# Masked multi-head graph attention, then three graph convolutions with layer norms

A Trainium2 kernel in raw Bass, and a series of changes to it. Each change is traced through the code, then its result is given.

For each of eight graphs the kernel projects the 3000 nodes, splits the query and key projections into three bf16 parts through a scratch tensor, and computes masked attention for four heads. It works in six chunks of 500 query nodes: region `k` computes the row maxima, masks and shifts of chunk `k` while it forms exponents and weighted values of chunk `k - 1`. The tensor engine multiplies and transposes, the vector engine does maxima, masking and normalisation, the scalar engine does `Exp` and empties PSUM, GPSIMD builds the masks and an fp8 adjacency in `AT`, and the sync queue issues the DMAs. A residual layer norm, three graph-convolution layers over `AT` and a second layer norm follow, with most of their arrays laid over the mask buffer `MT` through `work`. Hand-written counting semaphores order the engines.

## The inputs

The reference program's inputs, by name, type and shape:

~~~text
x: float32 [8, 3000, 64]
adj: float32 [8, 3000, 3000]
L0_gnn_kernel: float32 [4, 64, 16]
L0_gnn_attention_kernel: float32 [4, 64, 16]
L0_gnn_attention_kernel_2: float32 [4, 64, 16]
L0_gnn_bias: float32 [1, 1, 4, 16]
L1_gnn_Wm0: float32 [64, 64]
L1_gnn_Ws0: float32 [64, 64]
L1_gnn_b0: float32 [64]
L1_gnn_Wm1: float32 [64, 64]
L1_gnn_Ws1: float32 [64, 64]
L1_gnn_b1: float32 [64]
L1_gnn_Wm2: float32 [64, 64]
L1_gnn_Ws2: float32 [64, 64]
L1_gnn_b2: float32 [64]
~~~

## The kernel

This version passes the check below.

~~~python
from contextlib import ExitStack
import concourse.bass as bass
from concourse import mybir
F32 = mybir.dt.float32
BF16 = mybir.dt.bfloat16
FP8 = mybir.dt.float8e4
U8 = mybir.dt.uint8
ALU = mybir.AluOpType
ACT = mybir.ActivationFunctionType
AX = mybir.AxisListType
B, N, F = 8, 3000, 64
H, D = 4, 16
HD = H * D
P = 125
T = N // P
CT = 4
C = CT * P
NC = N // C
PIECE = 2 * C
NJ = N // PIECE
BPP = PIECE // P
LAYERS = 3
PAIRS = H // 2
KS = 6 * D
KX = KS + 2
V = D + 1
UNITS = CT * NJ * H
assert UNITS == T * PAIRS
PIECES = CT * NJ
LAG = 3
BIG = 2.0 ** 35
ONE8 = 56.0
EPS = 1e-5
NEG = -3.0e38
PART_S = (0, 0, 1, 1, 0, 2)
PART_O = (0, 1, 0, 1, 2, 0)
def region_plan():
    plan = [(4 * p + 1, "mask", p) for p in range(PIECES)]
    plan += [(12 * t + 14, "shift", t) for t in range(CT)]
    return sorted(plan)
PLAN = region_plan()
MISC_A, MISC_B = len(PLAN), 1
MISC_GRAPH = NC * (MISC_A + MISC_B)
TURN_OF = {(kind, i): n for n, (_, kind, i) in enumerate(PLAN)}
def build(nc, x, adj, kernel, att1, att2, bias, wm, ws, bb, out):
    scratch = nc.dram_tensor("scratch", (3, 2 * HD, N), BF16, kind="Internal").ap()
    with ExitStack() as ctx:
        def sb(name, shape, dt):
            return ctx.enter_context(nc.sbuf_tensor(name, shape, dt))
        def psum(name, shape, dt):
            return ctx.enter_context(nc.psum_tensor(name, shape, dt))
        def sem(name):
            return ctx.enter_context(nc.semaphore(name))
        AT = sb("AT", [P, T, N], U8)
        MT = sb("MT", [P, 2, T, C], BF16)
        FO = sb("FO", [KX, H, N], BF16)
        FS = sb("FS", [KS, 3, H, C], BF16)
        FQ = sb("FQ", [KX, 2, H, C], BF16)
        A32 = sb("A32", [P, 2, PIECE], F32)
        M16 = sb("M16", [P, 3, PIECE], BF16)
        E = sb("E", [128, 4, PIECE], F32)
        VA = sb("VA", [P, T, H, V], F32)
        OT = sb("OT", [128, C], F32)
        ON = sb("ON", [P, CT, H, V], F32)
        H0 = sb("H0", [P, T, HD], F32)
        ident = sb("ident", [128, 128], F32)
        ident16 = sb("ident16", [128, 128], BF16)
        cm = sb("cm", [P, H, NJ], F32)
        mx = sb("mx", [P, H], F32)
        sh = sb("sh", [P, H], F32)
        sh2 = sb("sh2", [P, H], F32)
        shift = sb("shift", [P, H, 2], BF16)
        den = sb("den", [P, CT, H], F32)
        rden = sb("rden", [P, CT, H], F32)
        wqk = sb("wqk", [F, 2 * HD], F32)
        wv = sb("wv", [F, HD], F32)
        biasb = sb("biasb", [P, HD], F32)
        HT = sb("HT", [F + 1, N], F32)
        W3 = sb("W3", [F + 1, LAYERS, 2 * F], F32)
        floor = sb("floor", [P, LAYERS], F32)
        mean = sb("mean", [P, T], F32)
        var = sb("var", [P, T], F32)
        std = sb("std", [P, T], F32)
        rstd = sb("rstd", [P, T], F32)
        work = MT[:, :, :, :].rearrange("p a t c -> p (a t c)").bitcast(F32)
        TF = T * F
        X = work[:, 0:TF].rearrange("p (t f) -> p t f", f=F)
        HC = work[:, TF:2 * TF].rearrange("p (t f) -> p t f", f=F)
        SELF = work[:, 2 * TF:3 * TF].rearrange("p (t f) -> p t f", f=F)
        TMP = work[:, 3 * TF:4 * TF].rearrange("p (t f) -> p t f", f=F)
        M3 = work[:, 4 * TF:4 * TF + T * 3 * F // 2].bitcast(BF16).rearrange("p (t c) -> p t c", c=3 * F)
        assert 4 * TF + T * 3 * F // 2 <= T * C
        free = E[:, :, :].rearrange("p s c -> p (s c)")
        xin = free[0:P, 0:2 * CT * F].rearrange("p (s t f) -> p s t f", s=2, f=F)
        at = 2 * CT * F
        xT = free[0:F, at:at + 2 * C].rearrange("p (s c) -> p s c", s=2)
        at += 2 * C
        rest = free[:, at:at + C]
        at += C
        parts = free[:, at:at + 3 * C].bitcast(BF16).rearrange("p (s a c) -> p s a c", s=2, a=3)
        assert at + 3 * C <= 4 * PIECE and 2 * HD == 128
        pA = psum("pA", [128, 2, 512], F32)
        pB = psum("pB", [128, 2, 2, 512], F32)
        pO = psum("pO", [128, 512], F32)
        misc = psum("misc", [128, 512], F32)
        misc16 = misc[:, :].bitcast(BF16).rearrange("p (b c) -> p b c", c=128)
        pAcc = pB[:, :, :, :].rearrange("p a b c -> p (a b) c")
        w_loaded = sem("w_loaded")
        consts = sem("consts")
        ident_step = sem("ident_step")
        w_turned = sem("w_turned")
        w_placed = sem("w_placed")
        x_in = [sem("x_in0"), sem("x_in1")]
        x_turned = sem("x_turned")
        x_sb = sem("x_sb")
        proj_full = sem("proj_full")
        val_full = sem("val_full")
        high_done = sem("high_done")
        val_done = sem("val_done")
        rest_done = sem("rest_done")
        mid_done = sem("mid_done")
        parts_done = sem("parts_done")
        scr_out = [sem("scr_out0"), sem("scr_out1")]
        fo_in = sem("fo_in")
        fs_in = sem("fs_in")
        a_in = [sem("a_in0"), sem("a_in1")]
        m16_ready = sem("m16_ready")
        fq_ready = sem("fq_ready")
        sn_full = sem("sn_full")
        max_done = sem("max_done")
        stat = sem("stat")
        shift_done = sem("shift_done")
        misc_full = sem("misc_full")
        misc_done = sem("misc_done")
        at_done = sem("at_done")
        sm_full = sem("sm_full")
        relu_done = sem("relu_done")
        sx_full = sem("sx_full")
        exp_done = sem("exp_done")
        pv_done = sem("pv_done")
        ot_done = sem("ot_done")
        fin = sem("fin")
        x_res = sem("x_res")
        ln = sem("ln")
        std_done = sem("std_done")
        x1_done = sem("x1_done")
        hc_ready = sem("hc_ready")
        ht_full = sem("ht_full")
        ht_done = sem("ht_done")
        wx_full = sem("wx_full")
        self_done = sem("self_done")
        m3_step = sem("m3_step")
        m3_done = sem("m3_done")
        acc_full = sem("acc_full")
        acc_done = sem("acc_done")
        add_done = sem("add_done")
        y_done = sem("y_done")
        y_out = sem("y_out")
        passed = sem("passed")
        x_v = x.rearrange("b (t p) f -> b p t f", p=P)
        out_v = out.rearrange("b (t p) f -> b p t f", p=P)
        adj_v = adj.rearrange("b (t p) (j c) -> b t j p c", p=P, c=PIECE)
        scr_v = scratch.rearrange("a p n -> p a n")
        id_p = ident[0:P, 0:P]
        id16 = ident16[0:P, 0:P]
        def banks(ap):
            return ap.rearrange("p (a c) -> p a c", a=2)
        def chunks(b, k):
            return b * NC + k
        def turns(b, k):
            if isinstance(k, int) and k == 0:
                return b * MISC_GRAPH
            return b * MISC_GRAPH + k * (MISC_A + MISC_B) - MISC_B
        N_CONST = 7
        def apart(eng):
            eng.sem_inc(passed, 1)
        block = ctx.enter_context(nc.Block())
        @block.sync
        def _(sp):
            for dst, src in ((wqk[:, 0:HD], att1), (wqk[:, HD:2 * HD], att2), (wv[:, :], kernel)):
                sp.dma_start(dst.rearrange("f (h d) -> f h d", h=H), src.rearrange("h f d -> f h d")
                             ).then_inc(w_loaded, 16)
            sp.dma_start(biasb[:, :], bias.rearrange("a b h d -> (a b h d)").partition_broadcast(P)
                         ).then_inc(w_loaded, 16)
            for l in range(LAYERS):
                sp.dma_start(SELF[0:F, l, :], ws[l]).then_inc(w_loaded, 16)
                sp.dma_start(TMP[0:F, l, :], wm[l]).then_inc(w_loaded, 16)
            sp.wait_ge(consts, N_CONST)
            for l in range(LAYERS):
                sp.dma_start(W3[F:F + 1, l, 0:F], bb[l].unsqueeze(0)).then_inc(w_loaded, 16)
            def load_x(b, c):
                if c >= 2:
                    sp.wait_ge(x_turned, chunks(b, c) - 1)
                    apart(sp)
                sp.dma_start(xin[:, c % 2, :, :], x_v[b, :, CT * c:CT * c + CT, :]
                             ).then_inc(x_in[c % 2], 16)
            def load_queries(k, slot):
                for g in range(6):
                    sp.dma_start(FS[D * g:D * g + D, slot, :, :],
                                 scratch[PART_S[g], 0:HD, bass.ds(k * C, C)].rearrange(
                                     "(h d) n -> d h n", h=H)).then_inc(fs_in, 16)
            def load_rows(b, k):
                for p in range(PIECES):
                    sp.wait_ge(m16_ready, chunks(b, k) * PIECES + p + 1)
                    apart(sp)
                    sp.dma_start(A32[:, p % 2, :], adj_v[b, k * CT + p // NJ, p % NJ]
                                 ).then_inc(a_in[p % 2], 16)
            with sp.Fori(0, B) as b:
                sp.wait_ge(y_done, b + 1)
                apart(sp)
                load_x(b, 0)
                load_x(b, 1)
                for c in range(NC):
                    sp.wait_ge(parts_done, chunks(b, c) + 1)
                    apart(sp)
                    sp.dma_start(scr_v[:, :, C * c:C * c + C], parts[:, c % 2, :, :]
                                 ).then_inc(scr_out[c % 2], 16)
                    if c + 2 < NC:
                        load_x(b, c + 2)
                for s in scr_out:
                    sp.wait_ge(s, (b + 1) * (16 * NC // 2))
                apart(sp)
                for g in range(6):
                    sp.dma_start(FO[D * g:D * g + D, :, :],
                                 scratch[PART_O[g], HD:2 * HD, :].rearrange("(h d) n -> d h n", h=H)
                                 ).then_inc(fo_in, 16)
                load_queries(0, 0)
                load_rows(b, 0)
                load_queries(1, 1)
                with sp.Fori(1, NC - 1) as k:
                    load_rows(b, k)
                    load_queries(k + 1, (k + 1) % 3)
                load_rows(b, NC - 1)
                sp.wait_ge(relu_done, (b + 1) * (NC * UNITS))
                apart(sp)
                sp.wait_ge(at_done, (b + 1) * T)
                apart(sp)
                sp.dma_start(X, x_v[b]).then_inc(x_res, 16)
                sp.wait_ge(y_done, b + 2)
                apart(sp)
                sp.dma_start(out_v[b], HC).then_inc(y_out, 16)
                sp.wait_ge(y_out, (b + 1) * 16)
                apart(sp)
        @block.tensor
        def _(pe):
            mm = nc.tensor.matmul
            pe.wait_ge(ident_step, 3)
            pe.wait_ge(w_loaded, 16 * (4 + 3 * LAYERS))
            for l in range(LAYERS):
                for o, w in ((0, SELF), (F, TMP)):
                    last = nc.tensor.transpose(pA[0:F, 0, 2 * F * l + o:2 * F * l + o + F], w[0:F, l, :],
                                               ident[0:F, 0:F])
            last.then_inc(w_turned, 1)
            pe.wait_ge(w_placed, 1)
            def prologue(b):
                for c in range(NC + 1):
                    if c < NC:
                        pe.wait_ge(x_in[c % 2], (b * (NC // 2) + c // 2 + 1) * 16)
                        if c >= 2:
                            pe.wait_ge(x_sb, chunks(b, c) - 1)
                        apart(pe)
                        for t in range(CT):
                            last = nc.tensor.transpose(pA[0:F, c % 2, P * t:P * t + P], xin[:, c % 2, t, :],
                                                       id_p)
                        last.then_inc(x_turned, 1)
                    if c >= 1:
                        d = c - 1
                        pe.wait_ge(x_sb, chunks(b, d) + 1)
                        if d >= 2:
                            pe.wait_ge(rest_done, chunks(b, d) - 1)
                            pe.wait_ge(val_done, chunks(b, d) - 1)
                        mm(pB[:, 0, d % 2, 0:C], wqk[:, :], xT[:, d % 2, :], start=True, stop=True
                           ).then_inc(proj_full, 1)
                        for t in range(CT):
                            last = mm(pB[0:P, 1, d % 2, F * t:F * t + F], xT[:, d % 2, P * t:P * t + P],
                                      wv[:, :], start=True, stop=True)
                        last.then_inc(val_full, 1)
            def scores_a(b, k, u):
                t, j, h = u // (NJ * H), u // H % NJ, u % H
                if u == 0:
                    pe.wait_ge(fs_in, (chunks(b, k) + 1) * 96)
                pe.wait_ge(max_done, chunks(b, k) * UNITS + u + 1)
                for a in range(2):
                    last = mm(pA[0:P, a, 0:C], FS[:, k % 3, h, P * t:P * t + P],
                              FO[0:KS, h, PIECE * j + C * a:PIECE * j + C * a + C], start=True, stop=True)
                last.then_inc(sn_full, 1)
            def turn(b, k, kind, i):
                n = turns(b, k) + TURN_OF[kind, i]
                pe.wait_ge(misc_done, n + 1)
                if kind == "mask":
                    pe.wait_ge(m16_ready, chunks(b, k) * PIECES + i + 3)
                    for s in range(BPP):
                        last = nc.tensor.transpose(misc16[0:P, s, 0:P], M16[:, i % 3, P * s:P * s + P], id16)
                else:
                    pe.wait_ge(shift_done, chunks(b, k) * CT + i + 1)
                    for h in range(H):
                        last = nc.tensor.transpose(misc16[KS:KX, h, 0:P], shift[:, h, :], id16)
                last.then_inc(misc_full, 1)
            def scores_b(b, k, u):
                i, pair = u // PAIRS, u % PAIRS
                pe.wait_ge(exp_done, chunks(b, k) * UNITS + u + 1)
                for a in range(2):
                    h = 2 * pair + a
                    last = mm(pB[0:P, u % 2, a, 0:C], FO[0:KS, h, P * i:P * i + P], FS[:, k % 3, h, :],
                              start=True, stop=True)
                last.then_inc(sm_full, 1)
            def exponent_b(b, k, u):
                i, pair = u // PAIRS, u % PAIRS
                if u == 0:
                    pe.wait_ge(fq_ready, chunks(b, k) + 1)
                    pe.wait_ge(misc_done, turns(b, k + 1) + 1)
                pe.wait_ge(relu_done, chunks(b, k) * UNITS + u + 1)
                for a in range(2):
                    h = 2 * pair + a
                    last = mm(pB[0:P, u % 2, a, 0:C], FO[0:KX, h, P * i:P * i + P], FQ[:, k % 2, h, :],
                              start=False, stop=True, skip_group_check=True)
                last.then_inc(sx_full, 1)
            def values_b(b, k, i):
                pe.wait_ge(exp_done, chunks(b, k) * UNITS + 2 * i + 4)
                for h in range(H):
                    last = mm(pO[32 * h:32 * h + V, 0:C], VA[:, i, h, :],
                              E[0:P, (2 * i + h // 2) % 4, C * (h % 2):C * (h % 2) + C],
                              start=(i == 0), stop=(i == T - 1))
                last.then_inc(pv_done, 1)
            def region(b, k, a, bb_):
                lag = LAG if a and bb_ else 0
                plan = list(PLAN) if a else []
                for s in range(UNITS + (4 if bb_ else 0)):
                    if bb_ and s < UNITS:
                        scores_b(b, k - 1, s)
                    if a and 0 <= s - lag < UNITS:
                        scores_a(b, k, s - lag)
                    if bb_ and 1 <= s <= UNITS:
                        exponent_b(b, k - 1, s - 1)
                    if bb_ and s >= 4 and s % 2 == 0:
                        values_b(b, k - 1, (s - 4) // 2)
                    while plan and plan[0][0] == s - lag:
                        turn(b, k, *plan.pop(0)[1:])
                for _, kind, i in plan:
                    turn(b, k, kind, i)
                if bb_:
                    pe.wait_ge(ot_done, (chunks(b, k - 1) + 1) * H)
                    n = turns(b, k) + (MISC_A if a else 0)
                    pe.wait_ge(misc_done, n + 1)
                    apart(pe)
                    for t in range(CT):
                        last = nc.tensor.transpose(misc[0:P, 128 * t:128 * t + 128], OT[:, P * t:P * t + P],
                                                   ident[:, :])
                    last.then_inc(misc_full, 1)
            wx = (pO, misc)
            def layer(b, l):
                n = b * LAYERS + l
                pe.wait_ge(hc_ready, b * (LAYERS + 1) + l + 1)
                for g in range(NC + 1):
                    if g < NC:
                        if g >= 2:
                            pe.wait_ge(ht_done, n * NC + g - 1)
                        apart(pe)
                        for t in range(CT):
                            last = nc.tensor.transpose(pA[0:F, g % 2, P * t:P * t + P], HC[:, CT * g + t, :],
                                                       id_p)
                        last.then_inc(ht_full, 1)
                    if g >= 1:
                        d = g - 1
                        pe.wait_ge(ht_done, n * NC + d + 1)
                        if d >= 2:
                            pe.wait_ge(m3_done, n * NC + d - 1)
                            pe.wait_ge(self_done, n * NC + d - 1)
                        for t in range(CT):
                            q = C * d + P * t
                            last = mm(wx[d % 2][0:P, 2 * F * t:2 * F * t + 2 * F], HT[:, q:q + P],
                                      W3[:, l, :], start=True, stop=True)
                        last.then_inc(wx_full, 1)
                pe.wait_ge(m3_done, (n + 1) * NC)
                apart(pe)
                for t in range(T):
                    if t % 2 == 0 and t >= 8:
                        pe.wait_ge(acc_done, n * (T // 2) + t // 2 - 3)
                        apart(pe)
                    for i in range(T):
                        last = mm(pAcc[0:P, t // 2 % 4, 3 * F * (t % 2):3 * F * (t % 2) + 3 * F],
                                  AT[:, i, P * t:P * t + P].bitcast(FP8), M3[:, i, :],
                                  start=(i == 0), stop=(i == T - 1))
                    if t % 2:
                        last.then_inc(acc_full, 1)
            with pe.Fori(0, B) as b:
                prologue(b)
                pe.wait_ge(fo_in, (b + 1) * 96)
                region(b, 0, True, False)
                with pe.Fori(1, NC) as k:
                    region(b, k, True, True)
                region(b, NC, False, True)
                with pe.Fori(0, LAYERS) as l:
                    layer(b, l)
        @block.vector
        def _(dve):
            v = nc.vector
            v.memset(FO[KS:KX, :, :], 1.0).then_inc(consts, 1)
            v.memset(VA[:, :, :, :], 1.0).then_inc(consts, 1)
            v.memset(OT[:, :], 0.0).then_inc(consts, 1)
            v.memset(W3[:, :, :], 0.0).then_inc(consts, 1)
            v.memset(HT[F:F + 1, :], 1.0).then_inc(consts, 1)
            v.memset(floor[:, 0:LAYERS - 1], 0.0).then_inc(consts, 1)
            v.memset(floor[:, LAYERS - 1:LAYERS], NEG).then_inc(consts, 1)
            dve.sem_inc(max_done, 1)
            dve.sem_inc(y_done, 1)
            dve.sem_inc(exp_done, 2)
            dve.sem_inc(misc_done, 1)
            dve.sem_inc(m16_ready, 2)
            dve.wait_ge(consts, N_CONST)
            def prologue(b):
                for c in range(NC):
                    n = chunks(b, c) + 1
                    dve.wait_ge(high_done, n)
                    if c >= 1:
                        dve.wait_ge(parts_done, n - 1)
                    v.tensor_tensor(rest, pB[:, 0, c % 2, 0:C], parts[:, c % 2, 0, :], ALU.subtract
                                    ).then_inc(rest_done, 1)
                    dve.wait_ge(rest_done, n)
                    v.tensor_copy(parts[:, c % 2, 1, :], rest).then_inc(mid_done, 1)
                    dve.wait_ge(mid_done, n)
                    v.tensor_tensor(parts[:, c % 2, 2, :], rest, parts[:, c % 2, 1, :], ALU.subtract
                                    ).then_inc(parts_done, 1)
            def maximum_a(b, k, u):
                p, h = u // H, u % H
                if h == 0:
                    dve.wait_ge(m16_ready, chunks(b, k) * PIECES + p + 3)
                dve.wait_ge(sn_full, chunks(b, k) * UNITS + u + 1)
                apart(dve)
                v.tensor_tensor_reduce(pA[0:P, :, 0:C], pA[0:P, :, 0:C], banks(M16[:, p % 3, :]), 1.0, NEG,
                                       ALU.add, ALU.max, cm[:, h, p % NJ:p % NJ + 1]).then_inc(max_done, 1)
            def shifts_a(b, k, t):
                n = (chunks(b, k) * CT + t) * 4
                dve.wait_ge(max_done, chunks(b, k) * UNITS + (t + 1) * NJ * H + 1)
                v.tensor_reduce(mx[:, :], cm[:, :, :], AX.X, ALU.max).then_inc(stat, 1)
                dve.wait_ge(stat, n + 1)
                v.tensor_scalar(sh2[:, :], mx[:, :], -1.25, None, ALU.mult).then_inc(stat, 1)
                dve.wait_ge(stat, n + 2)
                v.scalar_tensor_tensor(out=sh[:, :], in0=mx[:, :], scalar=-0.25, op0=ALU.mult,
                                       in1=sh2[:, :], op1=ALU.min).then_inc(stat, 1)
                dve.wait_ge(stat, n + 3)
                v.tensor_copy(shift[:, :, 0], sh[:, :]).then_inc(stat, 1)
                dve.wait_ge(stat, n + 4)
                v.tensor_tensor(shift[:, :, 1], sh[:, :], shift[:, :, 0], ALU.subtract
                                ).then_inc(shift_done, 1)
            def relu_b(b, k, u):
                if u == 0:
                    dve.wait_ge(misc_done, turns(b, k + 1) + 1)
                dve.wait_ge(sm_full, chunks(b, k) * UNITS + u + 1)
                i = u // PAIRS
                v.scalar_tensor_tensor(out=pB[0:P, u % 2, :, 0:C], in0=pB[0:P, u % 2, :, 0:C], scalar=0.0,
                                       op0=ALU.max, in1=MT[:, k % 2, i, :].unsqueeze(1).broadcast_to([P, 2, C]),
                                       op1=ALU.add).then_inc(relu_done, 1)
            def finish_b(b, k, n):
                f = chunks(b, k) * 5
                h0 = H0[:, bass.ds(k * CT, CT), :]
                h04 = h0.rearrange("p t (h d) -> p t h d", h=H)
                dve.wait_ge(misc_done, n + 2)
                v.tensor_scalar(den[:, :, :], ON[:, :, :, D], 1e-30, None, ALU.max).then_inc(fin, 1)
                dve.wait_ge(fin, f + 1)
                v.reciprocal(rden[:, :, :], den[:, :, :]).then_inc(fin, 1)
                dve.wait_ge(fin, f + 2)
                v.tensor_tensor(h04, ON[:, :, :, 0:D], rden[:, :, :].unsqueeze(3).broadcast_to([P, CT, H, D]),
                                ALU.mult).then_inc(fin, 1)
                dve.wait_ge(fin, f + 3)
                v.tensor_tensor(h0, h0, biasb[:, :].unsqueeze(1).broadcast_to([P, CT, HD]), ALU.add
                                ).then_inc(fin, 1)
                dve.wait_ge(fin, f + 4)
                v.tensor_scalar(h0, h0, 0.0, None, ALU.max).then_inc(fin, 1)
            def region(b, k, a, bb_):
                lag = LAG if a and bb_ else 0
                for s in range(UNITS + lag):
                    if a and 0 <= s - lag < UNITS:
                        maximum_a(b, k, s - lag)
                        if (s - lag + 1) % (NJ * H) == 0:
                            shifts_a(b, k, (s - lag) // (NJ * H))
                    if bb_ and s < UNITS:
                        relu_b(b, k - 1, s)
                if bb_:
                    finish_b(b, k - 1, turns(b, k) + (MISC_A if a else 0))
            def layernorm(n, m, first_in, dst, done):
                def bc(s):
                    return s[:, :].unsqueeze(2).broadcast_to([P, T, F])
                v.tensor_tensor(X, X, first_in, ALU.add).then_inc(ln, 1)
                dve.wait_ge(ln, n + 1)
                v.tensor_reduce(mean[:, :], X, AX.X, ALU.add).then_inc(ln, 1)
                dve.wait_ge(ln, n + 2)
                v.tensor_scalar(mean[:, :], mean[:, :], 1.0 / F, None, ALU.mult).then_inc(ln, 1)
                dve.wait_ge(ln, n + 3)
                v.tensor_tensor(X, X, bc(mean), ALU.subtract).then_inc(ln, 1)
                dve.wait_ge(ln, n + 4)
                v.tensor_tensor(TMP, X, X, ALU.mult).then_inc(ln, 1)
                dve.wait_ge(ln, n + 5)
                v.tensor_reduce(var[:, :], TMP, AX.X, ALU.add).then_inc(ln, 1)
                dve.wait_ge(ln, n + 6)
                v.tensor_scalar(var[:, :], var[:, :], 1.0 / F, EPS, ALU.mult, ALU.add).then_inc(ln, 1)
                dve.wait_ge(std_done, m)
                v.reciprocal(rstd[:, :], std[:, :]).then_inc(ln, 1)
                dve.wait_ge(ln, n + 8)
                v.tensor_tensor(dst, X, bc(rstd), ALU.mult).then_inc(done, 1)
            def layer(b, l):
                n = b * LAYERS + l
                for g in range(NC):
                    q = slice(CT * g, CT * g + CT)
                    wxm = wx[g % 2][0:P, :].rearrange("p (t c) -> p t c", t=CT)[:, :, F:2 * F]
                    dve.wait_ge(self_done, n * NC + g + 1)
                    if g >= 1:
                        dve.wait_ge(m3_done, n * NC + g)
                    v.tensor_tensor(TMP[:, q, :], wxm, M3[:, q, 0:F], ALU.subtract).then_inc(m3_step, 1)
                    dve.wait_ge(m3_step, (n * NC + g) * 2 + 1)
                    v.tensor_copy(M3[:, q, F:2 * F], TMP[:, q, :]).then_inc(m3_step, 1)
                    dve.wait_ge(m3_step, (n * NC + g) * 2 + 2)
                    v.tensor_tensor(M3[:, q, 2 * F:3 * F], TMP[:, q, :], M3[:, q, F:2 * F], ALU.subtract
                                    ).then_inc(m3_done, 1)
                for q in range(T // 2):
                    m = n * (T // 2) + q + 1
                    dve.wait_ge(acc_full, m)
                    v.tensor_reduce(TMP[:, 2 * q:2 * q + 2, :],
                                    pAcc[0:P, q % 4, 0:6 * F].rearrange("p (t a f) -> p t f a", t=2, a=3),
                                    AX.X, ALU.add).then_inc(acc_done, 1)
                    dve.wait_ge(acc_done, m)
                    v.tensor_tensor(HC[:, 2 * q:2 * q + 2, :], TMP[:, 2 * q:2 * q + 2, :],
                                    SELF[:, 2 * q:2 * q + 2, :], ALU.add).then_inc(add_done, 1)
                dve.wait_ge(add_done, (n + 1) * (T // 2))
                v.tensor_scalar(HC, HC, floor[:, bass.ds(l, 1)], None, ALU.max).then_inc(hc_ready, 1)
            wx = (pO, misc)
            with dve.Fori(0, B) as b:
                prologue(b)
                region(b, 0, True, False)
                with dve.Fori(1, NC) as k:
                    region(b, k, True, True)
                region(b, NC, False, True)
                dve.wait_ge(x_res, (b + 1) * 16)
                dve.wait_ge(fin, (b + 1) * (5 * NC))
                layernorm(b * 16, b * 2 + 1, H0[:, :, :], HC, hc_ready)
                with dve.Fori(0, LAYERS) as l:
                    layer(b, l)
                dve.wait_ge(x1_done, b + 1)
                dve.wait_ge(hc_ready, (b + 1) * (LAYERS + 1))
                layernorm(b * 16 + 8, b * 2 + 2, HC, HC, y_done)
        @block.scalar
        def _(act):
            cp = nc.scalar.copy
            act.wait_ge(consts, N_CONST)
            act.wait_ge(w_turned, 1)
            cp(W3[0:F, :, :], pA[0:F, 0, 0:2 * F * LAYERS].rearrange("p (l c) -> p l c", l=LAYERS)
               ).then_inc(w_placed, 1)
            def prologue(b):
                for c in range(NC + 1):
                    if c < NC:
                        act.wait_ge(x_turned, chunks(b, c) + 1)
                        if c >= 2:
                            act.wait_ge(val_full, chunks(b, c) - 1)
                        cp(xT[:, c % 2, :], pA[0:F, c % 2, 0:C]).then_inc(x_sb, 1)
                    if c >= 1:
                        d = c - 1
                        act.wait_ge(proj_full, chunks(b, d) + 1)
                        if d >= 2:
                            act.wait_ge(scr_out[d % 2], (b * (NC // 2) + d // 2) * 16)
                        cp(parts[:, d % 2, 0, :], pB[:, 0, d % 2, 0:C]).then_inc(high_done, 1)
                        act.wait_ge(val_full, chunks(b, d) + 1)
                        cp(VA[:, CT * d:CT * d + CT, :, 0:D],
                           pB[0:P, 1, d % 2, 0:CT * F].rearrange("p (t h d) -> p t h d", t=CT, h=H)
                           ).then_inc(val_done, 1)
            def empty(b, k, kind, i):
                act.wait_ge(misc_full, turns(b, k) + TURN_OF[kind, i] + 1)
                if kind == "mask":
                    t, j = i // NJ, i % NJ
                    cp(MT[:, k % 2, BPP * j:BPP * j + BPP, P * t:P * t + P], misc16[0:P, :, 0:P]
                       ).then_inc(misc_done, 1)
                else:
                    cp(FQ[KS:KX, k % 2, :, P * i:P * i + P], misc16[KS:KX, 0:H, 0:P]).then_inc(misc_done, 1)
            def exp_b(b, k, u):
                act.wait_ge(sx_full, chunks(b, k) * UNITS + u + 1)
                if u >= 4:
                    act.wait_ge(pv_done, chunks(b, k) * T + u // 2 - 1)
                nc.scalar.activation(banks(E[0:P, u % 4, :]), pB[0:P, u % 2, :, 0:C], ACT.Exp, scale=0.2
                                     ).then_inc(exp_done, 1)
            def region(b, k, a, bb_):
                lag = LAG if a and bb_ else 0
                plan = list(PLAN) if a else []
                for s in range(UNITS + (4 if bb_ else 0)):
                    if bb_ and 1 <= s <= UNITS:
                        exp_b(b, k - 1, s - 1)
                    while plan and plan[0][0] == s - lag:
                        empty(b, k, *plan.pop(0)[1:])
                if bb_:
                    act.wait_ge(pv_done, (chunks(b, k - 1) + 1) * T)
                    for h in range(H):
                        cp(OT[32 * h:32 * h + V, :], pO[32 * h:32 * h + V, 0:C]).then_inc(ot_done, 1)
                for _, kind, i in plan:
                    empty(b, k, kind, i)
                if bb_:
                    act.wait_ge(misc_full, turns(b, k) + (MISC_A if a else 0) + 1)
                    cp(ON[:, :, :, :], misc[0:P, :].rearrange("p (t h v) -> p t h v", t=CT, h=H)[:, :, :, 0:V]
                       ).then_inc(misc_done, 1)
            def root(n, m):
                act.wait_ge(ln, n + 7)
                nc.scalar.activation(std[:, :], var[:, :], ACT.Sqrt).then_inc(std_done, 1)
            wx = (pO, misc)
            def layer(b, l):
                n = b * LAYERS + l
                for g in range(NC + 1):
                    if g < NC:
                        act.wait_ge(ht_full, n * NC + g + 1)
                        cp(HT[0:F, C * g:C * g + C], pA[0:F, g % 2, 0:C]).then_inc(ht_done, 1)
                    if g >= 1:
                        d = g - 1
                        q = slice(CT * d, CT * d + CT)
                        w = wx[d % 2][0:P, :].rearrange("p (t c) -> p t c", t=CT)
                        act.wait_ge(wx_full, n * NC + d + 1)
                        cp(M3[:, q, 0:F], w[:, :, F:2 * F])
                        cp(SELF[:, q, :], w[:, :, 0:F]).then_inc(self_done, 1)
            with act.Fori(0, B) as b:
                prologue(b)
                region(b, 0, True, False)
                with act.Fori(1, NC) as k:
                    region(b, k, True, True)
                region(b, NC, False, True)
                root(b * 16, 0)
                act.wait_ge(hc_ready, b * (LAYERS + 1) + 1)
                cp(X, HC).then_inc(x1_done, 1)
                with act.Fori(0, LAYERS) as l:
                    layer(b, l)
                root(b * 16 + 8, 1)
        @block.gpsimd
        def _(pool):
            g = nc.gpsimd
            g.memset(ident[:, :], 0.0).then_inc(ident_step, 1)
            pool.wait_ge(ident_step, 1)
            g.affine_select(out=ident[:, :], in_=ident[:, :], compare_op=ALU.not_equal, fill=1.0, base=0,
                            pattern=[[-1, 128]], channel_multiplier=1).then_inc(ident_step, 1)
            pool.wait_ge(ident_step, 2)
            g.tensor_copy(ident16[:, :], ident[:, :]).then_inc(ident_step, 1)
            def quarter(b, k):
                pool.wait_ge(fs_in, (chunks(b, k) + 1) * 96)
                if k >= 2:
                    pool.wait_ge(sx_full, chunks(b, k - 1) * UNITS)
                apart(pool)
                g.tensor_scalar(FQ[0:KS, k % 2, :, :], FS[:, k % 3, :, :], 0.25, 1.0, ALU.mult, ALU.mult
                                ).then_inc(fq_ready, 1)
            def mask(b, k, p):
                pool.wait_ge(a_in[p % 2], (chunks(b, k) * (PIECES // 2) + p // 2 + 1) * 16)
                if p >= 3:
                    pool.wait_ge(max_done, chunks(b, k) * UNITS + (p - 2) * H + 1)
                    pool.wait_ge(misc_full, turns(b, k) + TURN_OF["mask", p - 3] + 1)
                elif k >= 1:
                    pool.wait_ge(max_done, chunks(b, k - 1) * UNITS + (p - 2 + PIECES) * H + 1)
                    pool.wait_ge(misc_full, turns(b, k - 1) + TURN_OF["mask", p - 3 + PIECES] + 1)
                apart(pool)
                g.tensor_scalar(M16[:, p % 3, :], A32[:, p % 2, :], -1.0, BIG, ALU.add, ALU.mult
                                ).then_inc(m16_ready, 1)
            def adjacency8(b, k, t):
                pool.wait_ge(misc_done, turns(b, k) + TURN_OF["mask", NJ * t + NJ - 1] + 2)
                q = C * k + P * t
                apart(pool)
                g.tensor_scalar(AT[:, :, q:q + P], MT[:, k % 2, :, P * t:P * t + P], ONE8 / BIG, ONE8,
                                ALU.mult, ALU.add).then_inc(at_done, 1)
            with pool.Fori(0, B) as b:
                for k in range(NC):
                    quarter(b, k)
                    for p in range(PIECES):
                        mask(b, k, p)
                        if p % NJ == NJ - 1 and p >= 2 * NJ - 1:
                            adjacency8(b, k, p // NJ - 1)
                    adjacency8(b, k, CT - 1)
_INS = ["x", "adj", "L0_gnn_kernel", "L0_gnn_attention_kernel", "L0_gnn_attention_kernel_2", "L0_gnn_bias",
        "L1_gnn_Wm0", "L1_gnn_Ws0", "L1_gnn_b0", "L1_gnn_Wm1", "L1_gnn_Ws1", "L1_gnn_b1",
        "L1_gnn_Wm2", "L1_gnn_Ws2", "L1_gnn_b2"]
def kernel(**inputs):
    import concourse.bacc as bacc
    import numpy as np
    from concourse.bass_utils import run_bass_kernel_spmd
    nc = bacc.Bacc("TRN2", target_bir_lowering=False, num_devices=1, dynamic_dma_scratch_size=1024)
    arrays, args = {}, {}
    for name in _INS:
        a = np.ascontiguousarray(inputs[name])
        arrays[f"in_{name}"] = a
        args[name] = nc.dram_tensor(f"in_{name}", a.shape, mybir.dt.from_np(a.dtype), kind="ExternalInput").ap()
    out = nc.dram_tensor("out_0", (B, N, F), F32, kind="ExternalOutput").ap()
    build(nc, args["x"], args["adj"], args["L0_gnn_kernel"], args["L0_gnn_attention_kernel"],
          args["L0_gnn_attention_kernel_2"], args["L0_gnn_bias"],
          [args[f"L1_gnn_Wm{l}"] for l in range(LAYERS)], [args[f"L1_gnn_Ws{l}"] for l in range(LAYERS)],
          [args[f"L1_gnn_b{l}"] for l in range(LAYERS)], out)
    r = run_bass_kernel_spmd(nc, [arrays], core_ids=[0])
    return r.results[0]["out_0"]
~~~

## The check

Each version is built for the chip and then run in the instruction-level simulator with its race detector on. The run must end, and the outputs must be finite and agree with the reference within bounds. A version can fail by a data race (a PSUM bank conflict among them), a semaphore race, a deadlock, NaN or inf, wrong values, a read of memory that it has not written, or a refusal by the build. The simulator fills memory that was never written with NaN and refuses most reads of bytes that still belong to an earlier tile.

## Change 1, to the kernel above

~~~diff
--- before.py
+++ after.py
@@ -171,9 +171,9 @@
             if isinstance(k, int) and k == 0:
                 return b * MISC_GRAPH
             return b * MISC_GRAPH + k * (MISC_A + MISC_B) - MISC_B
-        N_CONST = 7
+        N_CONST = 6
         def apart(eng):
-            eng.sem_inc(passed, 1)
+            eng.wait_ge(consts, N_CONST)
         block = ctx.enter_context(nc.Block())
         @block.sync
         def _(sp):
@@ -232,7 +232,6 @@
                     load_queries(k + 1, (k + 1) % 3)
                 load_rows(b, NC - 1)
                 sp.wait_ge(relu_done, (b + 1) * (NC * UNITS))
-                apart(sp)
                 sp.wait_ge(at_done, (b + 1) * T)
                 apart(sp)
                 sp.dma_start(X, x_v[b]).then_inc(x_res, 16)
~~~

The change lowers N_CONST from 7 to 6, makes apart wait on consts instead of incrementing passed, and drops one apart call in the sync block. Two things are to be checked: whether every memset counted by consts, the last one into floor included, is complete before its data is read, and whether the DMA into X still follows both the relu_done and at_done waits.

Seven vector memsets each add 1 to `consts`, in the order `FO`, `VA`, `OT`, `W3`, `HT`, and the two parts of `floor`. The VectorE queue is strict FIFO, so a count of 6 means that the first six are complete. The sync DMA into `W3[F:F + 1, l, 0:F]` and the scalar copy into `W3[0:F, :, :]` need only the fourth. The seventh, into `floor[:, LAYERS - 1:LAYERS]`, is read only by the vector engine, in `v.tensor_scalar(HC, HC, floor[:, bass.ds(l, 1)], None, ALU.max)`. Before that read, `dve.wait_ge(rest_done, n)` waits for a vector instruction queued behind the memset, so `floor` is written. The count ends at 7, so a wait for 6 inside `apart` holds no engine forever.

`X` lies in `work`, over `MT`. The sync stream still has the `relu_done` wait, 6 * 48 = 288 per graph for the vector reads of `MT`, and then the `at_done` wait, 24 per graph for the GPSIMD reads. Both stand ahead of `sp.dma_start(X, x_v[b])`, and the issuing sequencer waits before it dispatches the DMA.

Verdict: it passes the check.

Result: the version passed the check.

## Change 2, to the kernel above

~~~diff
--- before.py
+++ after.py
@@ -148,6 +148,7 @@
         ht_full = sem("ht_full")
         ht_done = sem("ht_done")
         wx_full = sem("wx_full")
+        hi_done = sem("hi_done")
         self_done = sem("self_done")
         m3_step = sem("m3_step")
         m3_done = sem("m3_done")
@@ -512,6 +513,7 @@
                     dve.wait_ge(m3_step, (n * NC + g) * 2 + 2)
                     v.tensor_tensor(M3[:, q, 2 * F:3 * F], TMP[:, q, :], M3[:, q, F:2 * F], ALU.subtract
                                     ).then_inc(m3_done, 1)
+                dve.wait_ge(self_done, (n + 1) * NC)
                 for q in range(T // 2):
                     m = n * (T // 2) + q + 1
                     dve.wait_ge(acc_full, m)
@@ -592,7 +594,7 @@
                     empty(b, k, kind, i)
                 if bb_:
                     act.wait_ge(misc_full, turns(b, k) + (MISC_A if a else 0) + 1)
-                    cp(ON[:, :, :, :], misc[0:P, :].rearrange("p (t h v) -> p t h v", t=CT, h=H)[:, :, :, 0:V]
+                    cp(ON[:, :, :, :].rearrange("p t h v -> p (t h v)"), misc[0:P, 0:CT * H * V]
                        ).then_inc(misc_done, 1)
             def root(n, m):
                 act.wait_ge(ln, n + 7)
@@ -609,7 +611,7 @@
                         q = slice(CT * d, CT * d + CT)
                         w = wx[d % 2][0:P, :].rearrange("p (t c) -> p t c", t=CT)
                         act.wait_ge(wx_full, n * NC + d + 1)
-                        cp(M3[:, q, 0:F], w[:, :, F:2 * F])
+                        cp(M3[:, q, 0:F], w[:, :, F:2 * F]).then_inc(hi_done, 1)
                         cp(SELF[:, q, :], w[:, :, 0:F]).then_inc(self_done, 1)
             with act.Fori(0, B) as b:
                 prologue(b)
~~~

The change adds hi_done on the copy into M3, adds a self_done wait before the accumulation loop, and copies misc into ON as one flat run. Two things are to be checked: whether the vector engine's waits in layer still order its reads of M3 and SELF, and whether columns 0:CT * H * V of misc hold the values of ON in (t, h, v) order.

In `layer` the vector engine still waits per group for `self_done` at `n * NC + g + 1`. The scalar engine's strict FIFO queue holds the `M3` copy ahead of the `SELF` copy that carries this increment, so both are written. At `g = 5` that wait already asks for `(n + 1) * NC`, the value of the added wait. `hi_done` has no reader.

`OT` has head `h` at rows `32 * h` to `32 * h + 16` and memset zeros in the other fifteen rows. Its transposes therefore put value `(t, h, v)` at `misc` column `128 * t + 32 * h + v`, a pitch of 32 per head, while `ON` has pitch 17. Copied flat, `ON[:, 0, 2, D]` takes column 50, a zero row of head 1, and `ON[:, 0, 2, 14]` takes column 48, head 1's softmax sum. Columns 84, 152 and 220 likewise give zero denominators for `t` = 1, 2, 3, beside numerators holding a sum.

`den` becomes 1e-30 and `rden` 1e30. `shift` puts the largest exponent at zero, so a sum is at least about one and `H0` about 1e30. In `layernorm`, subtracting the mean spreads that magnitude over the row, and `X` times `X` into `TMP`, which lies in `MT`, overflows fp32 to infinity.

Verdict: it produces NaN or inf.

Result: the version produced NaN or inf.

~~~text
NonfiniteError: MT has 192000 nonfinite elements, 100%
~~~

## Change 3, to the kernel above

~~~diff
--- before.py
+++ after.py
@@ -397,7 +397,6 @@
             v = nc.vector
             v.memset(FO[KS:KX, :, :], 1.0).then_inc(consts, 1)
             v.memset(VA[:, :, :, :], 1.0).then_inc(consts, 1)
-            v.memset(OT[:, :], 0.0).then_inc(consts, 1)
             v.memset(W3[:, :, :], 0.0).then_inc(consts, 1)
             v.memset(HT[F:F + 1, :], 1.0).then_inc(consts, 1)
             v.memset(floor[:, 0:LAYERS - 1], 0.0).then_inc(consts, 1)
~~~

The change removes the vector engine's memset of OT to zero, together with the increment of consts that it carried. Two things are to be checked: whether every row of OT that the final transpose in the tensor engine's region reads has been written, and whether consts reaches the N_CONST that the sync, vector and scalar blocks wait for.

`OT` is written in one other place, `cp(OT[32 * h:32 * h + V, :], pO[32 * h:32 * h + V, 0:C])`, which covers rows 0 to 16 of each group of 32. The transposes in the tensor engine's `region` read all 128 rows of `OT[:, P * t:P * t + P]`. Four times fifteen rows are then never written. Execution does not get that far.

`consts` now gets six increments: `FO`, `VA`, `W3`, `HT` and the two memsets of `floor`. `N_CONST` is still 7, and nothing else adds to it. The vector engine stops at its own `dve.wait_ge(consts, N_CONST)`, ahead of its first prologue, and the scalar engine at its first wait.

The sync queue has issued 4 + 6 loads and stops before the three into `W3`. `w_loaded` reaches 160, and the tensor engine waits for 16 * 13 = 208. GPSIMD's `quarter` needs `fs_in` at 96, whose loads the sync queue issues after its stop. Every engine is held by a count that stays at 6.

Verdict: it deadlocks.

Result: the version deadlocked.

~~~text
DeadlockException: Deadlock detected!
simulate(): machine quiescent with 17 timeline(s) still parked — deadlock:
  The program has branches, so an instruction said to be still to come may never run.
  Core 0: ACT is stuck at I-5285 (EventSemaphore, just before kernel.py:545): consts (Sem101) is 6 and must be >= 7. Everything found on this core that adds to it has run; DVE I-3594 (Memset, kernel.py:403) is the last in program order.
  Core 0: DVE is stuck at I-3602 (RegisterMove, just before kernel.py:416): consts (Sem101) is 6 and must be >= 7. Everything found on this core that adds to it has run; DVE I-3594 (Memset, kernel.py:403) is the last in program order.
[cut]
~~~

## Change 4, to the kernel above

~~~diff
--- before.py
+++ after.py
@@ -148,6 +148,7 @@
         ht_full = sem("ht_full")
         ht_done = sem("ht_done")
         wx_full = sem("wx_full")
+        hi_done = sem("hi_done")
         self_done = sem("self_done")
         m3_step = sem("m3_step")
         m3_done = sem("m3_done")
@@ -503,7 +504,7 @@
                 for g in range(NC):
                     q = slice(CT * g, CT * g + CT)
                     wxm = wx[g % 2][0:P, :].rearrange("p (t c) -> p t c", t=CT)[:, :, F:2 * F]
-                    dve.wait_ge(self_done, n * NC + g + 1)
+                    dve.wait_ge(hi_done, n * NC + g + 1)
                     if g >= 1:
                         dve.wait_ge(m3_done, n * NC + g)
                     v.tensor_tensor(TMP[:, q, :], wxm, M3[:, q, 0:F], ALU.subtract).then_inc(m3_step, 1)
@@ -512,6 +513,7 @@
                     dve.wait_ge(m3_step, (n * NC + g) * 2 + 2)
                     v.tensor_tensor(M3[:, q, 2 * F:3 * F], TMP[:, q, :], M3[:, q, F:2 * F], ALU.subtract
                                     ).then_inc(m3_done, 1)
+                dve.wait_ge(self_done, (n + 1) * NC)
                 for q in range(T // 2):
                     m = n * (T // 2) + q + 1
                     dve.wait_ge(acc_full, m)
@@ -609,7 +611,7 @@
                         q = slice(CT * d, CT * d + CT)
                         w = wx[d % 2][0:P, :].rearrange("p (t c) -> p t c", t=CT)
                         act.wait_ge(wx_full, n * NC + d + 1)
-                        cp(M3[:, q, 0:F], w[:, :, F:2 * F])
+                        cp(M3[:, q, 0:F], w[:, :, F:2 * F]).then_inc(hi_done, 1)
                         cp(SELF[:, q, :], w[:, :, 0:F]).then_inc(self_done, 1)
             with act.Fori(0, B) as b:
                 prologue(b)
~~~

The change signals hi_done after the copy into M3, lets the vector engine's layer start each group on it, and moves the self_done wait to before the accumulation loop. Two things are to be checked: whether the read of wxm and the copy into SELF can safely go unordered on one bank of wx, and whether SELF is complete before the add into HC.

For group 0, `wx[0]` is `pO`, 512 fp32 per partition, which is exactly one 2 KiB bank. The scalar engine reads it twice: the copy of columns `F:2 * F` into `M3`, which now adds 1 to `hi_done`, then the copy of columns `0:F` into `SELF`, which adds 1 to `self_done`. The vector engine waits only for `hi_done` at `n * NC + g + 1` before its subtract reads `wxm` from the same bank.

Once the first copy completes, the vector read can therefore run beside the second copy. Both cover partitions 0 to 124, all four quadrants, and no wait stands between them. The PSUM page says that two engines on one bank and quadrant collide, reads against reads and disjoint columns included. It describes wrong data and an error status on the chip, so this is not only a simulator rule. The conflict comes with the first group of the first layer.

`SELF` itself is safe: `dve.wait_ge(self_done, (n + 1) * NC)` asks for all six copies of the layer before the add into `HC`.

Verdict: it fails with a data race.

Result: the version failed with a data race.

~~~text
PsumBankConflict: PSUM bank conflict (core 0): DVE READ(pO) and the earlier Activation READ(pO) both use PSUM bank 6, partitions 0-31, and nothing orders them: the earlier instruction is Activation instruction #439 and engine DVE is only synchronized with Activation instructions through #438. Two engines may not access one 2048-byte PSUM bank within the same 32-partition quadrant at the same time, reads included and whether or not their bytes overlap (here partitions 0-124 on Activation and 0-124 on DVE): the bank is one single-ported RAM per partition and the hardware does not arbitrate. On trn2 the NEFF runs to completion and NRT reports TRAINIUM_NC_ERROR_TYPE_PSUM_COLLISION (NRT_EXEC_COMPLETED_WITH_ERR, code 1004), a colliding read can return corrupted data and a colliding Activation or DVE write is mostly dropped; measured for every pairing of a PE write, an Activation read or write and a DVE read or write in one block, clean across quadrants and across banks. Order the two with a semaphore wait, or put them on different banks. (neuron-cc's scheduler fences such pairs, in a pass concourse does not run; Tile serializes the accesses to each PSUM bank.)
[cut]
~~~
